# A change to a kernel

A Trainium2 kernel in raw Bass. Each change is traced through the code before it is run; then its result is given, and at the end why.

## The inputs

The reference program's inputs, by name, type and shape:

~~~text
x: float32 [384, 1024]
src: int32 [6144]
dst: int32 [6144]
edge_type_5: int32 [6144]
L0_gnn_edge_type_weights: float32 [4]
L0_gnn_wq: float32 [1024, 1024]
L0_gnn_bq: float32 [1024]
L0_gnn_wk: float32 [1024, 1024]
L0_gnn_bk: float32 [1024]
L0_gnn_wv: float32 [1024, 1024]
L0_gnn_bv: float32 [1024]
L0_gnn_wiq: float32 [1024, 1024]
L0_gnn_biq: float32 [1024]
L0_gnn_wik: float32 [1024, 1024]
L0_gnn_bik: float32 [1024]
L0_gnn_wiv: float32 [1024, 1024]
L0_gnn_biv: float32 [1024]
L0_gnn_wo: float32 [1024, 1024]
L0_gnn_bo: float32 [1024]
L0_ffn_gate_w: float32 [8, 1024]
L0_ffn_w1: float32 [8, 1024, 704]
L0_ffn_w2: float32 [8, 704, 1024]
L0_ffn_w3: float32 [8, 1024, 704]
~~~

## The kernel

This version passes the check below. Parts that the changes do not touch are left out, as marked.

~~~python
from contextlib import ExitStack
import concourse.bass as bass
from concourse import mybir
P = 128
F32 = mybir.dt.float32
F16 = mybir.dt.float16
BF16 = mybir.dt.bfloat16
I32 = mybir.dt.int32
ALU = mybir.AluOpType
ACT = mybir.ActivationFunctionType
AX = mybir.AxisListType
ds = bass.ds
W_SCALE = 64.0
# ... lines 14 to 16 left out
SLOTS = 6
def gnn_moe_kernel(nc, x_d, src_d, dst_d, etype_d, etw_d, wq, bq, wk, bk, wv, bv, wiq, biq,
                   wik, bik, wiv, biv, wo, bo, gate_w, w1, w2, w3, out_d):
    N, D = x_d.shape
    T = N // P
    KD = D // P
    E = src_d.shape[0]
    NB = E // P
# ... lines 25 to 27 left out
    FULL = HID // P
    HALF = HID - FULL * P
    NS = NE * HID // P
    CAP = 240
# ... lines 32 to 34 left out
    with ExitStack() as ctx:
        def sb(name, shape, dt=F32):
            return ctx.enter_context(nc.sbuf_tensor(name, shape, dt))
        def sem(name):
            return ctx.enter_context(nc.semaphore(name))
        bank = [ctx.enter_context(nc.psum_tensor(f"bank{i}", [P, 512], F32)) for i in range(8)]
        acc_bank = bank[2:4]
        score_bank = bank[4:6]
        t3_bank = [bank[6], bank[1]]
        pv_bank = [bank[7], bank[0]]
        ln_bank = bank[4:8]
# ... lines 46 to 48 left out
        xn = sb("xn", [P, T, D])
        xt = [sb("xt_hi", [P, KD, N], F16), sb("xt_lo", [P, KD, N], F16)]
        proj = {n: [sb(f"{n}t_hi", [P, KD, N], F16), sb(f"{n}t_lo", [P, KD, N], F16)] for n in "qkv"}
# ... lines 52 to 57 left out
        raw = [sb(f"raw{i}", [P, D]) for i in range(SLOTS)]
        wbt = [sb(f"w{b}", [P, 2, KD, P], F16) for b in range(3)]
        wb = [[w[:, h] for h in range(2)] for w in wbt]
        ybuf = [sb(f"y{b}", [P, N]) for b in range(2)]
        yv = sb("yv", [P, N])
        bias = sb("bias", [P, 7, KD])
# ... lines 64 to 74 left out
        mv = sb("mv", [P, T, 2])
        veps = sb("veps", [P, T])
        rstd = sb("rstd", [P, T])
# ... lines 78 to 84 stand in the diff
        edges_f = sb("edges_f", [NB, 4, P])
        edge = sb("edge", [P, 4, NB])
        keyb = sb("keyb", [P, NB, P])
        ot_room = keyb[:].rearrange("p b c -> p (b c)").bitcast(F16)
# ... lines 89 to 96 stand in the diff
        val_part = sb("val_part", [P, 4, NB])
# ... lines 98 to 103 stand in the diff
        sp_c = sb("sp_c", [P, 4])
        nsoft = sb("nsoft", [P, 4])
        def room(name, half, n):
            flat = proj[name][half][:].rearrange("p k n -> p (k n)").bitcast(F32)
            return [flat[:, N * i:N * (i + 1)] for i in range(n)]
        gate_n = sb("gate_n", [NE, D])
        gt = [sb("gt_hi", [P, KD, NE], F16), sb("gt_lo", [P, KD, NE], F16)]
# ... lines 111 to 115 left out
        before = sb("before", [P, NE, NE])
        after = sb("after", [P, NE, NE])
# ... lines 118 to 127 left out
        upper16 = sb("upper16", [P, P], F16)
# ... lines 129 to 144 left out
        slot_hot = [proj["v"][e // 2][:, 2 + 2 * (e % 2):4 + 2 * (e % 2), :].rearrange("p a n -> p (a n)")[:, 0:T * CAP]
# ... lines 146 to 148 left out
        xrows = [area(0), area(1)]
        staged = area(2)
        xn16 = xn[:].rearrange("p t d -> p (t d)").bitcast(F16)
# ... lines 152 to 158 stand in the diff
               xt[1][:].rearrange("p k n -> p (k n)").bitcast(F32)[:, 0:D], same[:]]
        high = [xrows[1][:, 0, :], xrows[1][:, 1, :], staged[:, 0, :]]
        neg16 = negmask[:].rearrange("p t n -> p (t n)").bitcast(F16)
        w2b = [[w[:].rearrange("p k c -> p (k c)") for w in wb[2]],
               [proj["q"][n][:].rearrange("p k n -> p (k n)")[:, 0:D] for n in range(2)]]
        mixed_w = [neg16[:, D * n:D * (n + 1)] for n in range(2)]
        last16 = [a.rearrange("p (s d) -> p s d", s=ST) for a in xg_flat[0]]
# ... lines 166 to 172 stand in the diff
        x_in = [sem(f"x_in{t}") for t in range(T)]
        edges_in = sem("edges_in")
        bias_in = sem("bias_in")
# ... lines 176 to 179 left out
        raw_in = [sem(f"raw_in{i}") for i in range(SLOTS)]
        out_done = sem("out_done")
        ident_ready = sem("ident_ready")
        consts = sem("consts")
# ... lines 184 to 187 left out
        shift_ready = sem("shift_ready")
        w_turned = sem("w_turned")
        w_half = sem("w_half")
        xn_ready = sem("xn_ready")
# ... lines 192 to 196 left out
        keys_compared = sem("keys_compared")
# ... lines 198 to 200 left out
        places_ready = sem("places_ready")
        mask_written = [sem(f"mask_written{c}") for c in range(2)]
# ... lines 203 to 205 left out
        w_landed = [sem(f"w_landed{b}") for b in range(3)]
        w_hi = sem("w_hi")
        w_lo = sem("w_lo")
        mm_done = sem("mm_done")
# ... lines 210 to 213 left out
        t3_turned = sem("t3_turned")
        t3_hi = sem("t3_hi")
# ... lines 216 to 262 left out
        last_split = sem("last_split")
        last_spread = sem("last_spread")
        high_in = [sem(f"high_in{t}") for t in range(T)]
# ... lines 266 to 273 stand in the diff
        WARM_UP = 24
        KEEP_UP = 26
# ... lines 276 to 330 left out
        def _(sp):
            for t in range(T):
                sp.dma_start(x[:, t, :], x_d[P * t:P * (t + 1), :]).then_inc(x_in[t], 16)
            outer = [(w, i) for w in (wq, wk, wv) for i in range(2)]
            inner_w = [(w, i) for i in range(2) for w, _ in inner]
            for k, (w, i) in enumerate(outer):
                sp.dma_start(raw[k][:], rows(w)[i]).then_inc(raw_in[k], 16)
# ... lines 338 to 348 stand in the diff
                w, i = block
                sp.dma_start(raw[k][:], rows(w)[base + i]).then_inc(raw_in[k], 16)
            for it in range(8):
                for k in range(6):
                    turn(it, k)
                    if it < 3:
                        load(k, outer[k], 2 * it + 2)
# ... lines 356 to 363 left out
            def mixed_up(s, n):
                slot, w = w1_slot[s] + n, (w1, w3)[n]
                dst = raw[slot][:].rearrange("p (k c) -> p k c", k=KD)
                for half, e, col in ((0, 2 * s, HID - HALF), (1, 2 * s + 1, 0)):
                    sp.dma_start(dst[:, :, HALF * half:HALF * (half + 1)],
                                 w[e].rearrange("(k p) c -> p k c", p=P)[:, :, col:col + HALF]
                                 ).then_inc(raw_in[slot], 16)
            def mixed_down(s):
                row = 2 * s * HID + HID - HALF
                sp.dma_start(raw[w2_slot[s]][:], w2_rows[row:row + P, :]).then_inc(raw_in[w2_slot[s]], 16)
            for k in range(2, 6):
                sp.wait_ge(w_lo, 6 * 8 + k + 1)
# ... lines 376 to 422 left out
            def load_w2(g, j):
                h, i = j // FULL, j % FULL
                slot = w2_slot[j % 2]
                sp.wait_ge(f_lo, l_before(g, 2, j))
                sp.dma_start(raw[slot][:], w2_rows[ds(2 * HID * g + (HID * h + HALF * h + P * i), P), :]
                             ).then_inc(raw_in[slot], 16)
            def sparse():
                with sp.Fori(0, NE // 2) as g:
                    for j in range(PT):
                        h, i = j // FULL, j % FULL
                        for n, w in enumerate((w1, w3)):
                            sp.wait_ge(f_lo, l_before(g, n, j))
# ... lines 435 to 438 left out
                for n in range(2 * T):
                    t, cols = n % T, slice(512 * (n // T), 512 * (n // T + 1))
                    sp.wait_ge(res_ready, n + 1)
                    sp.dma_start(out_d[P * t:P * (t + 1), cols], x[:, t, cols]).then_inc(out_done, 16)
                sp.wait_ge(out_done, 16 * 2 * T)
            choose(sp, nc.sync.engine, dense, sparse)
        @block.gpsimd
        def _(pool):
            steps = [0]
            def link(ins):
                steps[0] += 1
                ins.then_inc(pool_step, 1)
                pool.wait_ge(pool_step, steps[0])
            pool.memset(ident[:], 0.0)
# ... lines 453 to 471 stand in the diff
            pool.affine_select(out=after[:], in_=after[:], compare_op=ALU.is_gt, fill=0.0, base=0,
                               pattern=[[-1, NE], [1, NE]], channel_multiplier=0)
            pool.tensor_copy(spare[:], spare_i[:]).then_inc(consts, 1)
            pool.dma_start(mask_rows[1], masked[0][:].unsqueeze(1).to_broadcast([P, T, N])
                           ).then_inc(mask_written[1], 16)
            pool.wait_ge(edge_step, 1)
            for n in group_of:
# ... lines 479 to 482 left out
            pool.dma_start(mask_rows[0], negmask[:]).then_inc(mask_written[0], 16)
            pool.tensor_copy(iota[:], iota_i[:])
            for b in range(2):
                for hh in range(2):
                    pool.memset(k2_lo[b][hh][:], 0.0)
# ... lines 488 to 503 stand in the diff
            def stack_q(r):
                i = r % 2
# ... lines 506 to 521 left out
            for e in range(NE):
                ins = pool.tensor_copy(cwx[e], cw[:, :, e].unsqueeze(2).to_broadcast([P, T, P]))
            ins.then_inc(cwx_ready, 1)
# ... lines 525 to 527 left out
            def sparse():
# ... lines 529 to 541 left out
                for t in range(T):
                    pool.wait_ge(low_in[t], 16)
                    link(pool.tensor_scalar(low[t], low[t], wgt[0][:, t:t + 1], None, ALU.mult))
                    pool.tensor_tensor(x[:, t, :], x[:, t, :], low[t], ALU.add).then_inc(low_added, 1)
            choose(pool, nc.gpsimd.engine, lambda: None, sparse)
        @block.tensor
        def _(pe):
            def turn3(out_bank_, srcs):
                for j in range(3):
                    mm = pe.transpose(out_bank_[:, P * j:P * (j + 1)], srcs(j), ident[:])
                mm.then_inc(t3_turned, 1)
            def layer_norm_turns(c0, t):
                pe.wait_ge(xn_ready, (T if c0 else 0) + t + 1)
                for c in (2 * t, 2 * t + 1):
                    if c0 + c >= 4:
                        pe.wait_ge(t3_split, c0 + c - 3)
                    for j in range(4):
# ... lines 559 to 567 stand in the diff
                for k in ks:
                    for wi, ai in ((0, 0), (0, 1), (1, 0)):
# ... lines 570 to 572 left out
                if last:
                    mm.then_inc(mm_done, 1)
            def key_turns(n):
                pe.wait_ge(keyb_ready, n + 1)
                if n >= 2:
                    pe.wait_ge(keys_compared, n - 1)
                for j in range(4):
                    mm = pe.transpose(score_bank[n % 2][:, P * j:P * (j + 1)], keyb[:, 4 * group_of[n] + j, :], ident[:])
                mm.then_inc(keys_turned, 1)
            pe.wait_ge(ident_ready, 1)
# ... lines 583 to 606 stand in the diff
                product(acc_bank[0][:, cols], wb[0], [xt[0][:, :, cols], xt[1][:, :, cols]], range(KD), t == T - 1)
                if t == 1:
# ... lines 609 to 616 stand in the diff
            n = 0
# ... lines 618 to 624 stand in the diff
                        outer_unit(it, k)
                    for _ in range(keys_per_unit[it][k]):
# ... lines 627 to 631 left out
            def att_step(r, par, k, scores, tail, first):
# ... lines 633 to 647 left out
                if (k < 2 and tail) or (k >= 2 and scores):
                    kk = (k - 2) % 6
# ... lines 650 to 653 left out
                if (k < 3 and tail) or (k >= 3 and scores):
                    kk = (k - 3) % 6
# ... lines 656 to 931 left out
        def _(act):
            act.dma_start(edges_i[:, 0, :], src_d.rearrange("(b p) -> b p", p=P)).then_inc(edges_in, 16)
            act.dma_start(edges_i[:, 1, :], dst_d.rearrange("(b p) -> b p", p=P)).then_inc(edges_in, 16)
            act.dma_start(edges_i[:, 2, :], etype_d.rearrange("(b p) -> b p", p=P)).then_inc(edges_in, 16)
# ... lines 936 to 990 stand in the diff
            def att_step(r, par, k, scores, tail, first):
                a = 6 * r + (k - 6)
                if (k < 2 and tail) or (k >= 2 and scores):
                    kk = (k - 2) % 6
                    c = turn_count(r, f"P{kk}", first)
                    if not (first and k < 4):
                        act.wait_ge(pv_done, a - 3)
                    act.wait_ge(t3_turned, c + 1)
                    act.activation(pt[kk % 2][0][:].rearrange("p t c -> p (t c)"),
                                   turn_bank(f"P{kk}", first, r)[:, 0:N], ACT.Copy).then_inc(t3_hi, 1)
                if scores:
                    act.wait_ge(masked_max, a + 1)
                    act.activation(probs[k % 3][:], masked[k % 2][:], ACT.Exp, scale=-1.0,
                                   bias=negmax[:, k:k + 1], accum_out=rowsum[:, k:k + 1]).then_inc(prob_ready, 1)
            def value_part(r, par, first):
                c = turn_count(r, "V", first)
                act.wait_ge(t3_turned, c + 1)
                act.activation(v2[par][0][:].rearrange("p t c -> p (t c)"), turn_bank("V", first, r)[:, 0:N],
                               ACT.Copy).then_inc(t3_hi, 1)
            def output_part(r):
                c = turn_count(r, "O", False)
                act.wait_ge(t3_turned, c + 1)
                act.activation(ot[0][:, r - 2, :], turn_bank("O", False, r)[:, 0:N], ACT.Copy).then_inc(t3_hi, 1)
            def yi_part(it, k, b, y, scale, own_wait):
                if own_wait:
                    act.wait_ge(mm_done, 6 * it + (k + 1))
                act.activation(y, acc_bank[k % 2][:, 0:N], ACT.Identity, bias=b, scale=scale).then_inc(yi_ready, 1)
            def stack(count, parts):
                act.wait_ge(y_hi, count)
                act.activation(parts[1][DH:P, :], parts[0][DH:P, :], ACT.Copy).then_inc(stack_copied, 1)
# ... lines 1021 to 1062 left out
            def f_part(slot, landed, b, wait):
# ... lines 1064 to 1066 left out
                act.activation(wb[b][0][:].rearrange("p k c -> p (k c)"), raw[slot][:], ACT.Copy,
                               scale=W_SCALE).then_inc(f_hi, 1)
# ... lines 1069 to 1071 left out
            act.activation(gt[0][:].rearrange("p k e -> p (k e)"), acc_bank[1][:, 0:NE * KD], ACT.Copy,
                           scale=W_SCALE).then_inc(gate_hi, 1)
# ... lines 1074 to 1113 left out
            def landed(g, j, w):
                nth = FULL * g + (2 + j // 2)
# ... lines 1116 to 1126 left out
            def sparse():
# ... lines 1128 to 1159 left out
                for n in range(2 * ST):
# ... lines 1161 to 1165 left out
                    act.activation(last16[0][0:SR[st], st, 512 * half:512 * (half + 1)],
                                   out_bank[2 * st + half][0:SR[st], :],
                                   ACT.Copy, scale=W_BACK).then_inc(last_hi, 1)
            choose(act, nc.scalar.engine, dense, sparse)
        @block.vector
        def _(dve):
            counts = {}
            def link(ins, s):
                counts[s] = counts.get(s, 0) + 1
                ins.then_inc(s, 1)
                dve.wait_ge(s, counts[s])
            def var_of(t, n, chunks, step, base):
                dve.bn_aggr(mv[:, t, :], stats[:, t, 0:chunks].rearrange("p h s -> p (h s)")).then_inc(step, 1)
                dve.wait_ge(step, base + 1)
                dve.tensor_scalar(veps[:, t:t + 1], mv[:, t, 1:2], EPS, None, ALU.add).then_inc(step, 1)
# ... lines 1181 to 1186 left out
            def normed(n, t):
                dve.wait_ge(rstd_made, T * (n - 1) + t + 1)
                dve.tensor_scalar(xn[:, t, :], x[:, t, :], mv[:, t, 0:1], rstd[:, t:t + 1],
                                  ALU.subtract, ALU.mult).then_inc(xn_ready, 1)
            def layer_norm_lo(c0, hi0, t):
                for c in (2 * t, 2 * t + 1):
                    half = c % 2
                    part = (slice(None), slice(4 * half, 4 * half + 4), slice(P * t, P * (t + 1)))
                    lo_of_turn(c0 + c, hi0 + c + 1, ln_bank[c % 4][:].rearrange("p (k c) -> p k c", k=4),
                               xt[0][part], xt[1][part])
# ... lines 1197 to 1223 stand in the diff
            norm1_stats(2)
            shift_of(1)
            dve.wait_ge(edges_in, 48)
            dve.tensor_copy(edges_f[:, 0, :], edges_i[:, 0, :])
            dve.tensor_copy(edges_f[:, 1, :], edges_i[:, 1, :])
            link(dve.tensor_scalar(edges_f[:, 3, :], edges_i[:, 2, :], 0.0, 4.0, ALU.is_equal, ALU.mult), mask_step)
            link(dve.scalar_tensor_tensor(out=edges_f[:, 2, :], in0=edges_i[:, 2, :], scalar=-1.0,
                                          in1=edges_f[:, 3, :], op0=ALU.add, op1=ALU.add), mask_step)
            dve.scalar_tensor_tensor(out=edges_f[:, 3, :], in0=edges_i[:, 0, :], scalar=float(N),
# ... lines 1233 to 1244 stand in the diff
            dve.tensor_copy(bias[:].rearrange("p n r -> p (n r)"), pv_bank[0][:, 0:7 * KD]).then_inc(bias_ready, 1)
            dve.wait_ge(bias_ready, 1)
            link(dve.tensor_scalar(biasq[:], bias[:, 3, :], -0.125, None, ALU.mult), mask_step)
            def y_part(it, k, b, y, scale, hi_count=None, acc=None):
                if hi_count is None:
                    dve.wait_ge(mm_done, 6 * it + (k + 1))
                else:
                    dve.wait_ge(y_hi, hi_count)
                dve.tensor_scalar(y, (acc or acc_bank[k % 2])[:, 0:N], scale, b, ALU.mult, ALU.add
                                  ).then_inc(y_ready, 1)
            def y_lo(u1, hi_count, y, hi_part, lo_part):
                dve.wait_ge(y_ready, u1)
                dve.wait_ge(y_hi, hi_count)
# ... lines 1258 to 1276 stand in the diff
                                              op0=ALU.max, op1=ALU.add), mask_step)
                link(dve.tensor_scalar(nsoft[:], nsoft[:], -1.0, -1.0e-37, ALU.mult, ALU.min), mask_step)
                for k in range(4):
# ... lines 1280 to 1286 stand in the diff
                link(ins, mask_step)
                dve.tensor_tensor(val[:], val_part[:, 0, :], val_part[:, 2, :], ALU.add)
                dve.wait_ge(fill_ready, 1)
                for t in range(T):
                    ins = dve.scalar_tensor_tensor(out=negmask[:, t, P * t:P * (t + 1)], in0=ident[:],
                                                   scalar=nsoft[:, 3:4], in1=off_diag[:], op0=ALU.mult, op1=ALU.add)
                ins.then_inc(base_ready, 1)
            def outer_unit(it, k):
                n, i = k // 2, k % 2
                y_part(it, k, bias[:, n, i:i + 1] if isinstance(it, int) and it == 0 else bias[:, n, ds(2 * it + i, 1)],
                       ybuf[k % 2][:], W_BACK, 6 * it + (k + 1))
                y_lo(6 * it + (k + 1), 6 * it + (k + 1), ybuf[k % 2][:], proj["qkv"[n]][0][:, 2 * it + i, :],
                     proj["qkv"[n]][1][:, 2 * it + i, :])
# ... lines 1300 to 1315 stand in the diff
                tp = 1 - par
                if scores:
# ... lines 1318 to 1322 left out
                    if (k < 4 and tail) or k >= 4:
                        kk = (k - 4) % 6
                        dve.reciprocal(rinv[:, kk:kk + 1], rowsum[:, kk:kk + 1]).then_inc(inv_ready, 1)
                    dve.tensor_tensor_reduce(out=masked[k % 2][:], in0=score_bank[k % 2][:, 0:N],
                                             in1=negmask[:, k % 3, :], scale=1.0, scalar=3.0e38, op0=ALU.add,
                                             op1=ALU.min, accum_out=negmax[:, k:k + 1]).then_inc(masked_max, 1)
                if (k < 4 and tail) or (k >= 4 and scores):
                    kk = (k - 4) % 6
                    if not scores:
                        dve.wait_ge(prob_ready, a - 3)
                        dve.reciprocal(rinv[:, kk:kk + 1], rowsum[:, kk:kk + 1]).then_inc(inv_ready, 1)
# ... lines 1334 to 1338 left out
                if (k < 2 and tail) or (k >= 2 and scores):
                    kk = (k - 2) % 6
# ... lines 1341 to 1351 left out
            def inner_phase(r, it, i, att_on, tail):
                for m in range(3):
# ... lines 1354 to 1366 left out
                    elif m == 1:
                        dve.wait_ge(yi_ready, 3 * r + 2)
                        dve.wait_ge(y_hi, 2 * r + (U_INNER + 2))
                        for hh in range(2):
                            own = slice(DH * hh, DH * (hh + 1))
                            ins = dve.tensor_tensor(k2_lo[i][hh][own, :], ybuf[1][own, :], k2[i][own, :], ALU.subtract)
# ... lines 1373 to 1393 left out
            def residual(r):
                c = C_OUT + r
                dve.wait_ge(t3_turned, c + 1)
                part = x[:, :, P * r:P * (r + 1)]
# ... lines 1398 to 1440 left out
            for t in range(T):
                dve.tensor_tensor(cmp_a[:, t], cmp_a[:, t], before[:], ALU.mult)
                ins = dve.tensor_tensor(cmp_b[:, t], cmp_b[:, t], after[:], ALU.mult)
# ... lines 1444 to 1453 left out
            def slots():
# ... lines 1455 to 1461 left out
                for e in range(NE):
                    for t in range(T):
                        ins = dve.tensor_scalar(slot_hot[e][:, t, :], iota[:, 0:CAP], posm[:, t, e:e + 1], None,
                                                ALU.is_equal)
                ins.then_inc(hot_ready, 1)
            def tokens():
                dve.wait_ge(tok_made, 1)
                for st, rows_ in enumerate(SR):
                    part = (slice(0, rows_), slice(NE * st, NE * (st + 1)))
# ... lines 1471 to 1476 left out
            def picks():
# ... lines 1478 to 1480 left out
                for e in range(1, NE):
                    ins = dve.tensor_scalar(pos[:, :, e], pos[:, :, e], float(CAP * e), None, ALU.add)
                link(ins, slot_step)
                for n in range(2):
# ... lines 1485 to 1491 left out
                    ins = dve.tensor_reduce(wgt[n][:], spick[:], AX.X, ALU.add)
# ... lines 1493 to 1495 left out
            def step(s, par, nxt, e, mixed=None, own=True):
# ... lines 1497 to 1512 left out
                else:
# ... lines 1514 to 1523 left out
                    for h in range(2):
                        rows_ = slice(HALF * h, HALF * (h + 1))
                        ins = dve.tensor_tensor(hid[b][rows_, :], g3[b][rows_, :], cwb[2 * mixed + h][rows_, :], ALU.mult)
# ... lines 1527 to 1564 left out
            def sparse():
# ... lines 1566 to 1570 left out
                def mixed_result(t):
                    for half in range(2):
# ... lines 1573 to 1576 left out
                        part = x[:, t, 512 * half:512 * (half + 1)]
# ... lines 1578 to 1662 left out
~~~

## The check

Each version is built for the chip and then run in the instruction-level simulator with its race detector on. The run must end, and the outputs must be finite and agree with the reference within bounds. A version can fail by a data race, a semaphore race, a deadlock, NaN or inf, wrong values, a read of memory that it has not written, or a refusal by the build. The simulator fills memory that was never written with NaN and refuses most reads of bytes that still belong to an earlier tile.

## Change 1, to the kernel above

~~~diff
--- before.py
+++ after.py
@@ -78,7 +78,8 @@
         mhalf = sb("mhalf", [P, T])
         shift = sb("shift", [P, T])
         ident = sb("ident", [P, P])
-        upper = sb("upper", [P, P])
+        later_than = sb("later_than", [P, 4 * P])
+        upper = later_than[:, 0:P]
         iota_i = sb("iota_i", [P, N], I32)
         iota = sb("iota", [P, N], F16)
         edges_i = sb("edges_i", [NB, 3, P], I32)
@@ -89,8 +90,8 @@
         ot = [ot_room[:, KD * N * h:KD * N * (h + 1)].rearrange("p (k n) -> p k n", k=KD) for h in range(2)]
         later = sb("later", [P, NB])
         kept = sb("kept", [P, NB])
-        spare_i = sb("spare_i", [P, 1], I32)
-        spare = sb("spare", [P, 1])
+        spare_i = sb("spare_i", [P, 4], I32)
+        spare = sb("spare", [P, 4])
         key_off = sb("key_off", [P, NB])
         place = sb("place", [P, NB], I32)
         val = sb("val", [P, NB])
@@ -98,6 +99,7 @@
         off_diag = sb("off_diag", [P, P])
         over = keyb[:].rearrange("p b c -> p (b c)")[:, 0:T * N].rearrange("p (t n) -> p t n", t=T)
         same = sb("same", [P, 8 * P])
+        same16 = same[:].bitcast(F16)
         etw = sb("etw", [P, 4])
         sp_a = sb("sp_a", [P, 4])
         sp_b = sb("sp_b", [P, 4])
@@ -152,7 +154,6 @@
         xg_flat = [[xn16[:, 2048 * n:2048 * (n + 1)] for n in (0, 1)],
                    [xn16[:, 4096:6144], negmask[:].rearrange("p t n -> p (t n)").bitcast(F16)[:, 0:2048]]]
         row_flat = lambda a: a[:].rearrange("p k n -> p (k n)")[:, 0:2 * D].rearrange("p (h d) -> p h d", h=2)
-        wn_first = row_flat(proj["v"][0])
         wn = [xn16[:, 2 * D * n:2 * D * (n + 1)].rearrange("p (h d) -> p h d", h=2) for n in range(3)]
         xg = [[a[:, 0:KD * CAP].rearrange("p (k c) -> p k c", k=KD) for a in pair] for pair in xg_flat]
         low = [xt[0][:].rearrange("p k n -> p (k n)").bitcast(F32)[:, 0:D],
@@ -166,7 +167,7 @@
         last_hot = proj["v"][1][:, 4:6, :]
         early_sig = sb("early_sig", [P, T])
         tok_f = sb("tok_f", [P, NE * ST])
-        mask_dram = [nc.dram_tensor(f"edge_mask{c}", [N * N + P, 1], F32).ap() for c in range(2)]
+        mask_dram = [nc.dram_tensor(f"edge_mask{c}", [N * N + 4 * P, 1], F32).ap() for c in range(2)]
         mask_rows = [m[0:N * N, :].rearrange("(t p n) o -> p t (n o)", t=T, p=P) for m in mask_dram]
         xn_dram = nc.dram_tensor("normed_rows", [N, D], F32).ap()
         y_dram = nc.dram_tensor("expert_rows", [NE * CAP, D], F32).ap()
@@ -266,8 +267,12 @@
         block = ctx.enter_context(nc.Block())
         def flat(a):
             return a[:].rearrange("p t n -> p (t n)")
+        def on_pe(it, k, outer):
+            return outer and (k % 3 == 2 or (isinstance(it, int) and it == 0 and k < 2))
+        def nth_on_pe(it, k):
+            return k if isinstance(it, int) and it == 0 and k < 2 else 2 + 2 * it + k // 3
         def turned(k):
-            return k // 3 + (1 if k % 3 == 2 else 0)
+            return k // 3 - (7 if k % 3 == 2 else 0)
         keys_per_unit = [[0, 2, 1, 1, 1, 1], [1, 1, 1, 1, 1, 1]]
         GROUPS = NB // 4
         group_of = [n // 2 + (GROUPS // 2 if n % 2 else 0) for n in range(GROUPS)]
@@ -338,11 +343,10 @@
             def turn(it, k):
                 u = 6 * it + k
                 sp.wait_ge(w_lo, u + 1)
-                if u < 2:
+                if on_pe(it, k, it < 4):
                     return
-                if u >= 3:
-                    sp.wait_ge(mm_done, u - 2)
-                src = wn_first if u == 2 else wn[k % 3]
+                sp.wait_ge(mm_done, u - 2)
+                src = wn[k % 3]
                 sp.dma_start_transpose(wbt[k % 3][:].rearrange("p h k c -> p (h k) c"),
                                        src.rearrange("p h d -> p (h d)")).then_inc(w_landed[k % 3], 16)
             def load(k, block, base):
@@ -453,19 +457,19 @@
             link(pool.memset(mhalf[:], -0.5))
             pool.affine_select(out=ident[:], in_=ident[:], compare_op=ALU.not_equal, fill=1.0, base=0,
                                pattern=[[-1, P]], channel_multiplier=1).then_inc(ident_ready, 1)
-            pool.memset(upper[:], 1.0)
+            pool.memset(later_than[:], 1.0)
             pool.memset(before[:], 1.0)
             pool.memset(after[:], 1.0)
             pool.memset(masked[0][:], 0.0)
             pool.memset(negmask[:].rearrange("p t n -> p (t n)"), ABSENT).then_inc(fill_ready, 1)
-            pool.iota(spare_i[:], pattern=[[0, 1]], base=N * N, channel_multiplier=1)
+            pool.iota(spare_i[:], pattern=[[P, 4]], base=N * N, channel_multiplier=1)
             link(pool.iota(iota_i[:], pattern=[[1, N]], base=0, channel_multiplier=0))
             def rstd_of(t, step, count):
                 pool.wait_ge(step, count)
                 pool.tensor_tensor(rstd[:, t:t + 1], veps[:, t:t + 1], mhalf[:, t:t + 1], ALU.pow).then_inc(rstd_made, 1)
             for t in range(T):
                 rstd_of(t, norm_step, 4 * t + 4)
-            pool.affine_select(out=upper[:], in_=upper[:], compare_op=ALU.is_gt, fill=0.0, base=0,
+            pool.affine_select(out=upper, in_=upper, compare_op=ALU.is_gt, fill=0.0, base=0,
                                pattern=[[1, P]], channel_multiplier=-1)
             pool.affine_select(out=before[:], in_=before[:], compare_op=ALU.is_gt, fill=0.0, base=0,
                                pattern=[[1, NE], [-1, NE]], channel_multiplier=0)
@@ -488,16 +492,17 @@
             pool.memset(ones16[:], 1.0)
             link(pool.iota(ids_i[:], pattern=[[P, T]], base=1, channel_multiplier=1))
             pool.tensor_copy(ids[:], ids_i[:])
-            pool.tensor_copy(upper16[:], upper[:]).then_inc(consts, 1)
-            def write_batch(c, b):
-                pool.wait_ge(mask_written[c], 16 * (b % (NB // 2) + 1))
-                pool.indirect_dma_start(mask_dram[c], bass.IndirectOffsetOnAxis(ap=place[:, b:b + 1], axis=0),
-                                        val[:, b:b + 1], None).then_inc(mask_written[c], 16)
-            for n in range(0, GROUPS, 2):
-                pool.wait_ge(places_ready, n + 2)
+            pool.tensor_copy(upper16[:], upper).then_inc(consts, 1)
+            def write_group(c, s):
+                pool.wait_ge(places_ready, 2 * s + c + 1)
+                pool.wait_ge(mask_written[c], 16 * (4 * s + 1))
                 for j in range(4):
-                    for c in range(2):
-                        write_batch(c, 4 * group_of[n + c] + j)
+                    b = 4 * group_of[2 * s + c] + j
+                    pool.indirect_dma_start(mask_dram[c], bass.IndirectOffsetOnAxis(ap=place[:, b:b + 1], axis=0),
+                                            val[:, b:b + 1], None).then_inc(mask_written[c], 16)
+            for s in range(GROUPS // 2):
+                for c in range(2):
+                    write_group(c, s)
             for c, dst in enumerate((negmask[:], over)):
                 pool.wait_ge(mask_written[c], 16 * (NB // 2 + 1))
                 pool.dma_start(dst, mask_rows[c]).then_inc(mask_in, 16)
@@ -559,9 +564,9 @@
                         k = 4 * (c % 2) + j
                         mm = pe.transpose(ln_bank[c % 4][:, P * j:P * (j + 1)], xn[:, t, P * k:P * (k + 1)], ident[:])
                     mm.then_inc(t3_turned, 1)
-            def w_ready(it, k):
-                if isinstance(it, int) and it == 0 and k < 2:
-                    pe.wait_ge(w_lo, k + 1)
+            def w_ready(it, k, outer=False):
+                if on_pe(it, k, outer):
+                    pe.wait_ge(w_lo, 6 * it + (k + 1))
                 else:
                     pe.wait_ge(w_landed[k % 3], 32 * it + 16 * turned(k))
             def product(acc, w, act, ks, last):
@@ -583,24 +588,24 @@
             for _ in range(WARM_UP):
                 pe.transpose(bank[0][:, 0:P], ident[:], ident[:])
             layer_norm_turns(0, 0)
-            def weight_turns(u):
-                pe.wait_ge(raw_in[u], 16)
-                if u == 1:
-                    pe.wait_ge(w_lo, 1)
+            def weight_turns(it, k):
+                pe.wait_ge(raw_in[k], 16 * it + 16)
+                if not (isinstance(it, int) and it == 0 and k == 0):
+                    pe.wait_ge(w_lo, k if isinstance(it, int) and it == 0 and k < 3 else 6 * it + (k - 2))
                 for half in range(2):
                     for j in range(4):
-                        k = 4 * half + j
-                        mm = pe.transpose(bank[half][:, P * j:P * (j + 1)], raw[u][:, P * k:P * (k + 1)], ident[:])
+                        kk = 4 * half + j
+                        mm = pe.transpose(bank[half][:, P * j:P * (j + 1)], raw[k][:, P * kk:P * (kk + 1)], ident[:])
                     mm.then_inc(w_turned, 1)
-            weight_turns(0)
+            weight_turns(0, 0)
             layer_norm_turns(0, 1)
             pe.wait_ge(edges_f_ready, 1)
             for j in range(4):
                 mm = pe.transpose(acc_bank[1][:, 64 * j:64 * j + NB], edges_f[:, j, :], ident[0:NB, 0:NB])
             mm.then_inc(edges_turned, 1)
             layer_norm_turns(0, 2)
-            weight_turns(1)
-            w_ready(0, 0)
+            weight_turns(0, 1)
+            w_ready(0, 0, True)
             for t in range(T):
                 pe.wait_ge(t3_split, 2 * (t + 1))
                 cols = slice(P * t, P * (t + 1))
@@ -609,8 +614,12 @@
                     pe.wait_ge(bias_in, 16 * 7)
                     pe.transpose(pv_bank[0][:, 0:7 * KD], bias_rows[:],
                                  ident[0:7 * KD, 0:7 * KD]).then_inc(bias_turned, 1)
+            def turn_ahead(it, k):
+                if k % 3 == 0:
+                    weight_turns(it, k + 2)
             def outer_unit(it, k):
-                w_ready(it, k)
+                turn_ahead(it, k)
+                w_ready(it, k, True)
                 pe.wait_ge(y_hi, 6 * it + (k - 1))
                 pe.wait_ge(y_ready, 6 * it + (k - 1))
                 product(acc_bank[k % 2][:, 0:N], wb[k % 3], xt, range(KD), True)
@@ -618,7 +627,8 @@
             for it in range(2):
                 for k in range(1 - it, 6):
                     if it == 0 and k == 1:
-                        w_ready(0, 1)
+                        weight_turns(0, 2)
+                        w_ready(0, 1, True)
                         pe.wait_ge(edge_step, 2)
                         product(acc_bank[1][:, 0:N], wb[1], xt, range(KD), True)
                     else:
@@ -936,55 +946,61 @@
             act.dma_start(etw[:], etw_d.partition_broadcast(P)).then_inc(etw_in, 16)
             for n, b in enumerate((bq, bk, bv, biq, bik, biv, bo)):
                 act.dma_start(bias_rows[KD * n:KD * (n + 1), :], b.rearrange("(r p) -> r p", p=P)).then_inc(bias_in, 16)
+            def layer_norm_hi(c0, t):
+                for c in (2 * t, 2 * t + 1):
+                    half = c % 2
+                    act.wait_ge(t3_turned, c0 + c + 1)
+                    act.activation(xt[0][:, 4 * half:4 * half + 4, P * t:P * (t + 1)],
+                                   ln_bank[c % 4][:].rearrange("p (k c) -> p k c", k=4), ACT.Copy).then_inc(t3_hi, 1)
+            def w_turned_hi(it, k):
+                nth = nth_on_pe(it, k)
+                if not (isinstance(it, int) and it == 0 and k < 3):
+                    act.wait_ge(mm_done, 6 * it + (k - 2))
+                for half in range(2):
+                    act.wait_ge(w_turned, 2 * nth + (half + 1))
+                    ins = act.activation(wb[k % 3][0][:, 4 * half:4 * half + 4, :],
+                                         bank[half][:].rearrange("p (k c) -> p k c", k=4), ACT.Copy, scale=W_SCALE)
+                    ins.then_inc(w_half if half == 0 else w_hi, 1)
+            def w_part(it, k, outer=False):
+                if on_pe(it, k, outer):
+                    w_turned_hi(it, k)
+                    return
+                act.wait_ge(raw_in[k], 16 * it + 16)
+                if not (isinstance(it, int) and (6 * it + k < 5 or 6 * it + k == 26)):
+                    act.wait_ge(w_landed[k % 3], 32 * it + 16 * (turned(k) - 1))
+                act.activation(wn[k % 3][:, 0, :], raw[k][:], ACT.Copy, scale=W_SCALE).then_inc(w_hi, 1)
+            def shifted(t):
+                act.wait_ge(shift_ready, t)
+                act.activation(xn[:, t, :], x[:, t, :], ACT.Identity, bias=shift[:, t:t + 1],
+                               scale=rstd[:, t:t + 1]).then_inc(xn_ready, 1)
+            def w_ahead(it, k, outer=False):
+                w_part(it if k < 4 else it + 1, (k + 2) % 6, outer and (k < 4 or not (isinstance(it, int) and it == 3)))
+            layer_norm_hi(0, 0)
+            shifted(1)
+            w_turned_hi(0, 0)
+            shifted(2)
+            layer_norm_hi(0, 1)
+            layer_norm_hi(0, 2)
+            w_turned_hi(0, 1)
+            w_part(0, 2, True)
             act.wait_ge(etw_in, 16)
             act.activation(sp_a[:], etw[:], ACT.Abs).then_inc(soft_step, 1)
             act.wait_ge(soft_step, 1)
             act.activation(sp_b[:], sp_a[:], ACT.Exp, scale=-1.0).then_inc(soft_step, 1)
             act.wait_ge(soft_step, 2)
             act.activation(sp_c[:], sp_b[:], ACT.Ln, bias=1.0).then_inc(soft_step, 1)
-            def layer_norm_hi(c0, t):
-                for c in (2 * t, 2 * t + 1):
-                    half = c % 2
-                    act.wait_ge(t3_turned, c0 + c + 1)
-                    act.activation(xt[0][:, 4 * half:4 * half + 4, P * t:P * (t + 1)],
-                                   ln_bank[c % 4][:].rearrange("p (k c) -> p k c", k=4), ACT.Copy).then_inc(t3_hi, 1)
-            def w_part(it, k):
-                u = 6 * it + k
-                act.wait_ge(raw_in[k], 16 * it + 16)
-                if not (isinstance(u, int) and u < 5):
-                    act.wait_ge(w_landed[k % 3], 32 * it + 16 * (turned(k) - 1))
-                nat = wn_first if isinstance(u, int) and u == 2 else wn[k % 3]
-                act.activation(nat[:, 0, :], raw[k][:], ACT.Copy, scale=W_SCALE).then_inc(w_hi, 1)
-            def w_turned_hi(u):
-                for half in range(2):
-                    act.wait_ge(w_turned, 2 * u + half + 1)
-                    ins = act.activation(wb[u][0][:, 4 * half:4 * half + 4, :],
-                                         bank[half][:].rearrange("p (k c) -> p k c", k=4), ACT.Copy, scale=W_SCALE)
-                    ins.then_inc(w_half if half == 0 else w_hi, 1)
-            def shifted(t):
-                act.wait_ge(shift_ready, t)
-                act.activation(xn[:, t, :], x[:, t, :], ACT.Identity, bias=shift[:, t:t + 1],
-                               scale=rstd[:, t:t + 1]).then_inc(xn_ready, 1)
-            def w_ahead(it, k):
-                w_part(it if k < 4 else it + 1, (k + 2) % 6)
-            layer_norm_hi(0, 0)
-            shifted(1)
-            w_turned_hi(0)
-            shifted(2)
-            layer_norm_hi(0, 1)
-            layer_norm_hi(0, 2)
-            w_turned_hi(1)
             def y_part(it, k, n, b, dst, count, scale):
                 act.wait_ge(mm_done, 6 * it + (k + 1))
                 act.activation(dst, acc_bank[k % 2][:, 0:N], ACT.Identity, bias=b, scale=scale).then_inc(y_hi, 1)
             act.wait_ge(bias_ready, 1)
             for k in range(6):
-                w_ahead(0, k)
+                if k >= 1:
+                    w_ahead(0, k, True)
                 n, i = k // 2, k % 2
                 y_part(0, k, n, bias[:, n, i:i + 1], proj["qkv"[n]][0][:, i, :], k + 1, W_BACK)
             with act.Fori(1, 4) as it:
                 for k in range(6):
-                    w_ahead(it, k)
+                    w_ahead(it, k, True)
                     n, i = k // 2, k % 2
                     y_part(it, k, n, bias[:, n, ds(2 * it + i, 1)], proj["qkv"[n]][0][:, 2 * it + i, :],
                            6 * it + (k + 1), W_BACK)
@@ -1197,27 +1213,29 @@
             def lo_of_turn(c, hi_count, src, hi_part, lo_part):
                 dve.wait_ge(t3_hi, hi_count)
                 dve.tensor_tensor(lo_part, src, hi_part, ALU.subtract).then_inc(t3_split, 1)
-            def w_part(it, k):
-                u = 6 * it + k
-                nat = wn_first if isinstance(u, int) and u == 2 else wn[k % 3]
-                dve.wait_ge(w_hi, u + 1)
-                dve.scalar_tensor_tensor(out=nat[:, 1, :], in0=raw[k][:], scalar=W_SCALE, in1=nat[:, 0, :],
+            def w_turned_lo(it, k):
+                nth = nth_on_pe(it, k)
+                for half in range(2):
+                    dve.wait_ge(*((w_half, nth + 1) if half == 0 else (w_hi, 6 * it + (k + 1))))
+                    part = slice(4 * half, 4 * half + 4)
+                    ins = dve.scalar_tensor_tensor(out=wb[k % 3][1][:, part, :],
+                                                   in0=bank[half][:].rearrange("p (k c) -> p k c", k=4),
+                                                   scalar=W_SCALE, in1=wb[k % 3][0][:, part, :],
+                                                   op0=ALU.mult, op1=ALU.subtract)
+                ins.then_inc(w_lo, 1)
+            def w_part(it, k, outer=False):
+                if on_pe(it, k, outer):
+                    w_turned_lo(it, k)
+                    return
+                dve.wait_ge(w_hi, 6 * it + (k + 1))
+                dve.scalar_tensor_tensor(out=wn[k % 3][:, 1, :], in0=raw[k][:], scalar=W_SCALE, in1=wn[k % 3][:, 0, :],
                                          op0=ALU.mult, op1=ALU.subtract).then_inc(w_lo, 1)
-            def w_ahead(it, k):
-                w_part(it if k < 4 else it + 1, (k + 2) % 6)
+            def w_ahead(it, k, outer=False):
+                w_part(it if k < 4 else it + 1, (k + 2) % 6, outer)
             def shift_of(t):
                 dve.wait_ge(rstd_made, t + 1)
                 dve.scalar_tensor_tensor(out=shift[:, t:t + 1], in0=mv[:, t, 0:1], scalar=-1.0, in1=rstd[:, t:t + 1],
                                          op0=ALU.mult, op1=ALU.mult).then_inc(shift_ready, 1)
-            def w_turned_lo(u):
-                for half in range(2):
-                    dve.wait_ge(*((w_half, u + 1) if half == 0 else (w_hi, u + 1)))
-                    part = slice(4 * half, 4 * half + 4)
-                    ins = dve.scalar_tensor_tensor(out=wb[u][1][:, part, :],
-                                                   in0=bank[half][:].rearrange("p (k c) -> p k c", k=4),
-                                                   scalar=W_SCALE, in1=wb[u][0][:, part, :],
-                                                   op0=ALU.mult, op1=ALU.subtract)
-                ins.then_inc(w_lo, 1)
             norm1_stats(0)
             norm1_stats(1)
             normed(1, 0)
@@ -1233,12 +1251,13 @@
                                      in1=edges_i[:, 1, :], op0=ALU.mult, op1=ALU.add).then_inc(edges_f_ready, 1)
             shift_of(2)
             layer_norm_lo(0, 0, 0)
-            w_turned_lo(0)
+            w_turned_lo(0, 0)
             layer_norm_lo(0, 0, 1)
             dve.wait_ge(edges_turned, 1)
             dve.tensor_copy(edge[:, 3, :], acc_bank[1][:, 192:192 + NB]).then_inc(edge_step, 1)
             layer_norm_lo(0, 0, 2)
-            w_turned_lo(1)
+            w_turned_lo(0, 1)
+            w_part(0, 2, True)
             dve.tensor_copy(edge[:, 0:3, :], acc_bank[1][:, 0:192].rearrange("p (j b) -> p j b", j=3)[:, :, 0:NB]
                             ).then_inc(edge_step, 1)
             dve.wait_ge(bias_turned, 1)
@@ -1258,19 +1277,21 @@
                 dve.tensor_tensor(lo_part, y, hi_part, ALU.subtract).then_inc(y_split, 1)
             def compare_keys(n):
                 dve.wait_ge(keys_turned, n + 1)
-                if n >= 2:
-                    dve.wait_ge(keys_compared, n - 1)
+                if n >= 1:
+                    dve.wait_ge(keys_compared, n)
+                at = 0
                 for j in range(4):
-                    b = 4 * group_of[n] + j
-                    ins = dve.scalar_tensor_tensor(out=same[:, P * (4 * (n % 2) + j):P * (4 * (n % 2) + j + 1)], in0=score_bank[n % 2][:, P * j:P * (j + 1)],
-                                                   scalar=edge[:, 3, b:b + 1], in1=upper[:], op0=ALU.is_equal,
-                                                   op1=ALU.mult, accum_out=later[:, b:b + 1])
+                    b, width = 4 * group_of[n] + j, P * (4 - j)
+                    ins = dve.scalar_tensor_tensor(out=same16[:, at:at + width], in0=score_bank[n % 2][:, P * j:4 * P],
+                                                   scalar=edge[:, 3, b:b + 1], in1=later_than[:, 0:width],
+                                                   op0=ALU.is_equal, op1=ALU.mult, accum_out=later[:, b:b + 1])
+                    at += width
                 ins.then_inc(keys_compared, 1)
                 part = slice(4 * group_of[n], 4 * group_of[n] + 4)
                 dve.wait_ge(keys_compared, n + 1)
                 link(dve.scalar_tensor_tensor(out=kept[:, part], in0=later[:, part], scalar=0.5, in1=key_off[:, part],
                                               op0=ALU.is_lt, op1=ALU.mult), mask_step)
-                dve.tensor_scalar(place[:, part], kept[:, part], spare[:, 0:1], None, ALU.add).then_inc(places_ready, 1)
+                dve.tensor_tensor(place[:, part], kept[:, part], spare[:], ALU.add).then_inc(places_ready, 1)
             def edge_values():
                 dve.wait_ge(soft_step, 3)
                 link(dve.scalar_tensor_tensor(out=nsoft[:], in0=etw[:], scalar=0.0, in1=sp_c[:],
@@ -1280,7 +1301,8 @@
                     dve.tensor_scalar(val_part[:, k, :], edge[:, 2, :], float(k), nsoft[:, k:k + 1],
                                       ALU.is_equal, ALU.mult)
                 dve.wait_ge(consts, 1)
-                dve.tensor_scalar(key_off[:], edge[:, 3, :], spare[:, 0:1], None, ALU.subtract)
+                dve.tensor_tensor(key_off[:].rearrange("p (g j) -> p g j", j=4), edge[:, 3, :].rearrange("p (g j) -> p g j", j=4),
+                                  spare[:].unsqueeze(1).to_broadcast([P, GROUPS, 4]), ALU.subtract)
                 link(dve.tensor_scalar(off_diag[:], ident[:], 0.0, ABSENT, ALU.is_equal, ALU.mult), mask_step)
                 for k in (0, 2):
                     ins = dve.tensor_tensor(val_part[:, k, :], val_part[:, k, :], val_part[:, k + 1, :], ALU.add)
@@ -1300,16 +1322,17 @@
             c = 0
             for it in range(2):
                 for k in range(6):
-                    w_ahead(it, k)
                     if it == 0 and k == 0:
                         edge_values()
+                    else:
+                        w_ahead(it, k, True)
                     for _ in range(keys_per_unit[it][k]):
                         compare_keys(c)
                         c += 1
                     outer_unit(it, k)
             with dve.Fori(2, 4) as it:
                 for k in range(6):
-                    w_ahead(it, k)
+                    w_ahead(it, k, True)
                     outer_unit(it, k)
             def att_step(r, par, k, scores, tail, first):
                 a = 6 * r + (k - 6)
~~~

### Trace

1. Diff in order.
 - `later_than` [P,4P] replaces `upper`, which becomes its first P columns.
 - `spare_i` and `spare` go to [P,4]; `same16` is an F16 view of `same`; `wn_first` goes; `mask_dram` gets N*N+4P rows.
 - `on_pe`, `nth_on_pe` and a new `turned` arrive; sp `turn` skips units on the tensor engine.
 - Pool: memset, iota and select of the new shapes; `write_group` leaves four scatters in flight.
 - PE: `weight_turns(it, k)` through bank[0] and bank[1] for every outer k%3==2; `turn_ahead`.
 - ACT and DVE: `w_turned_hi`/`w_turned_lo` take (it, k); unit 2 is split early; the soft chain moves later; `compare_keys` spans the rest of its group.

2. Do the `w_landed[2]` counts agree? Units (0..3, 2) and (0..3, 5) make eight skipped DMA transposes. The first is (4,2): `32 * it + 16 * turned(k)` = 128 + 16*(0-7) = 16. Then (4,5): 128 + 16*(1-7) = 32, and (5,2): 160-112 = 48. ACT's reuse wait uses `turned(k) - 1`: (4,2) gives 0 and is exempted by `== 26`; (4,5) gives 16. Buffers 0 and 1 keep `k // 3`: (0,3) is 16, (1,0) is 32. The counts match the printed transposes.

3. Counts on the PE path. `nth_on_pe`: (0,0)=0, (0,1)=1, (0,2)=2, (0,5)=3, (1,2)=4, (3,5)=9. PE issues in exactly that order: two by hand, (0,2) before unit 1, (0,5) at the head of unit 3, (1,2) at the head of unit (1,0). Each gives two `w_turned`, one `w_half`, one `w_hi` and one `w_lo`. ACT waits `2 * nth + (half + 1)`, so (0,2) waits 5 and 6. DVE waits `w_half` nth+1 and `w_hi` 6*it+k+1, so 3 and 3. Units off this path also add one `w_hi` and one `w_lo`, in unit order, so these waits fit too.

4. Are bank[0] and bank[1] free when PE writes them? The wait is `k` for it=0, k<3, else `6 * it + (k - 2)`. (0,2) waits w_lo 2, the split of unit 1. (0,5) waits 3, the split of unit 2. (1,2) waits 6, unit 5. (3,5) waits 21, unit (3,2). The previous turn is always three units back (one back at the start), so both readers are finished: DVE's last half waits on ACT's `w_hi`. ACT and DVE also never share a bank: DVE reads half 0 after `w_half`, while ACT may be on half 1 in another bank. The Trainium skill (PSUM) makes a collision a matter of bank and quadrant, and these are separate banks.
 Attention later uses these banks as `t3_bank[1]` and `pv_bank[1]`, but PE itself passes `w_ready(3, 5, True)`, w_lo 24, first. Where `KEEP_UP` is used is left out.

5. Is wb[2] overwritten while a product reads it? ACT waits `mm_done` 6*it+k-2: (0,5) waits 3, unit 2 finished; (3,2) waits 18. DVE writes the low half only after ACT's increment. The product waits for w_lo of its own unit, which covers ACT's writes through DVE. At (4,2) sp waits `mm_done` u-2 = 24 before the DMA. Ordered throughout.

6. Raw slots: PE now reads raw[2] and raw[5]. sp reloads after `sp.wait_ge(w_lo, u + 1)`, which follows the turns. PE waits `16 * it + 16` on raw_in before reading: 16 for the first load, 32 for (1,2). The removed `wn_first` has no remaining user in printed lines, since unit 2 no longer goes through a row buffer. The first wn[2] write is at unit 26, long after xn row 2 was turned.

7. Is there a startup cycle? PE: weight_turns(0,1), unit 0, weight_turns(0,2) needing w_lo 2, then `w_ready(0, 1, True)` and edge_step 2. DVE: `w_turned_lo(0, 1)`, `w_part(0, 2, True)`, then the second edge_step. ACT: `w_turned_hi(0, 1)`, then `w_part(0, 2, True)` with no mm_done wait. PE turns unit 2 before it waits for edge_step, so DVE can advance. The soft chain follows on ACT and depends on nothing from DVE's `edge_values`, which waits soft_step 3.
 At unit 3, PE turns (0,5) on w_lo 3; w_landed[0] 16 needs w_lo 4, which DVE gives in w_ahead(0,1) before its key comparisons. Unit 5 needs w_lo 6: DVE at k=3 follows mm_done 3, and ACT waits the same 3. Middle trip it=2: (2,2) waits w_lo 12 and mm_done 12, both from unit 11. Last trip: (3,5) waits w_lo 21 at the head of unit (3,3). `w_ahead(3, 4)` and `(3, 5)` name (4,0), (4,1), off the PE path whatever `outer` is. No loop of waits is found.

8. Comparison arithmetic. Widths are 512, 384, 256, 128, offsets 0, 512, 896, 1152, end 1280 of `same16`'s 2048. The source `[:, P * j:4 * P]` starts at block j, so the strictly-upper first P columns of `later_than` face its own block and the ones face later blocks. `later` then counts later equal keys anywhere in the group, with sums up to 511 in F32. There is one PSUM input, `in1` is in SBUF, the output is F16 in SBUF, and `accum_out` is F32. Each group reuses `same16`: `dve.wait_ge(keys_compared, n)` for n >= 1 closes the overwrite. A builder objection to an F16 body beside an F32 accumulator is not shown.

9. Who fills `later_than` and `spare`? Pool memsets all 4P columns, then selects columns 0:P after a link; the `consts` increment on the spare copy follows and DVE waits for it in `edge_values`, before any comparison. `spare[p, j]` = N*N + 128j + p, at most N*N+511, inside the enlarged tensor. `key_off` subtracts spare[j] for b = 4g+j through [P, GROUPS, 4]; `place` adds the same [P,4] back. A kept edge gives its key, a dropped one its private spare row; all stay below 2^24, where the Trainium skill (VectorE) has fp32 integers exact.

10. Scatters. Four in flight on one tensor: can two hit one row? Within a group the kept keys are distinct by step 8 and spare rows are distinct across p and j, so no address repeats. The Trainium skill (DMA) says that the ordering a kernel author has between two DMAs is the completion semaphore, and none is needed among disjoint rows. Between groups, `16 * (4 * s + 1)`: s=0 waits 16 for the fill; s=1 waits 80, the fill plus four; s=5 waits 336. It is always the full total outstanding, so no partial count satisfies it early. The final wait is 16*(NB//2+1) = 400 with the 12 groups that `keys_per_unit` sums to (NB 48): 1+24 increments. `places_ready` 2s+c+1 matches n = 2s+c. A detector that took a scatter as touching the whole tensor would object; nothing printed says so.

11. Remaining places: space grows by about 1.6 KiB per partition, and the total cannot be formed. Later phases' uses of `w_landed[2]`, if any, are left out.

12. Weighing: no fault was met. The riskiest new access is the four concurrent scatters, closed by the group-wide `later` count and the four-column `spare`; next are the PSUM turns, closed by `6 * it + (k - 2)`. A pass is expected, with the remaining doubt on how overlapping scatters are judged and on unseen users of the banks.

Verdict before the run: it passes the check (chance of passing: 77 in 100).

### Result

The version passed the check. It also gave the right result on a Trainium2 chip.

## Why change 1 passed

A near version failed with a data race:

~~~text
RaceCondition: Single-core race (core 0)
WRITE(edge_mask0) without proper synchronization with prior op WRITE(edge_mask0) that updates mask_written0 to 128, but this WRITE only waited on mask_written0 >= 80. Both are SDMA packets (numbered per (queue, engine) ring, over the whole run, in the order their producers registered them): prior is packet #12 on SWDGE queue 0 (qPoolDynamic) engine 2; current is packet #13 on SWDGE queue 0 (qPoolDynamic) engine 2: same ring (engine 2), but no packet from #12 up to (not including) #13 carries DMB or WB, and a bit on the later packet itself orders nothing before it. Remedy: DMB or WB on the earl [cut]
[cut]
~~~

From that version to this one:

~~~diff
--- before.py
+++ after.py
@@ -91,6 +91,6 @@
         later = sb("later", [P, NB])
         kept = sb("kept", [P, NB])
-        spare_i = sb("spare_i", [P, 1], I32)
-        spare = sb("spare", [P, 1])
+        spare_i = sb("spare_i", [P, 4], I32)
+        spare = sb("spare", [P, 4])
         key_off = sb("key_off", [P, NB])
         place = sb("place", [P, NB], I32)
@@ -168,5 +168,5 @@
         early_sig = sb("early_sig", [P, T])
         tok_f = sb("tok_f", [P, NE * ST])
-        mask_dram = [nc.dram_tensor(f"edge_mask{c}", [N * N + P, 1], F32).ap() for c in range(2)]
+        mask_dram = [nc.dram_tensor(f"edge_mask{c}", [N * N + 4 * P, 1], F32).ap() for c in range(2)]
         mask_rows = [m[0:N * N, :].rearrange("(t p n) o -> p t (n o)", t=T, p=P) for m in mask_dram]
         xn_dram = nc.dram_tensor("normed_rows", [N, D], F32).ap()
@@ -463,5 +463,5 @@
             pool.memset(masked[0][:], 0.0)
             pool.memset(negmask[:].rearrange("p t n -> p (t n)"), ABSENT).then_inc(fill_ready, 1)
-            pool.iota(spare_i[:], pattern=[[0, 1]], base=N * N, channel_multiplier=1)
+            pool.iota(spare_i[:], pattern=[[P, 4]], base=N * N, channel_multiplier=1)
             link(pool.iota(iota_i[:], pattern=[[1, N]], base=0, channel_multiplier=0))
             def rstd_of(t, step, count):
@@ -1292,5 +1292,5 @@
                 link(dve.scalar_tensor_tensor(out=kept[:, part], in0=later[:, part], scalar=0.5, in1=key_off[:, part],
                                               op0=ALU.is_lt, op1=ALU.mult), mask_step)
-                dve.tensor_scalar(place[:, part], kept[:, part], spare[:, 0:1], None, ALU.add).then_inc(places_ready, 1)
+                dve.tensor_tensor(place[:, part], kept[:, part], spare[:], ALU.add).then_inc(places_ready, 1)
             def edge_values():
                 dve.wait_ge(soft_step, 3)
@@ -1302,5 +1302,6 @@
                                       ALU.is_equal, ALU.mult)
                 dve.wait_ge(consts, 1)
-                dve.tensor_scalar(key_off[:], edge[:, 3, :], spare[:, 0:1], None, ALU.subtract)
+                dve.tensor_tensor(key_off[:].rearrange("p (g j) -> p g j", j=4), edge[:, 3, :].rearrange("p (g j) -> p g j", j=4),
+                                  spare[:].unsqueeze(1).to_broadcast([P, GROUPS, 4]), ALU.subtract)
                 link(dve.tensor_scalar(off_diag[:], ident[:], 0.0, ABSENT, ALU.is_equal, ALU.mult), mask_step)
                 for k in (0, 2):
~~~

The riskiest place is `write_group`. After `places_ready` it waits once on `mask_written[c]`, for `16 * (4 * s + 1)`, and then issues four scatters into one `mask_dram[c]` with nothing between them. The removed `write_batch` waited before every scatter, and that protected the single spare column in the earlier passing kernel.

Without those waits, the four must not share a row. Kept edges do not: `later` now counts equal keys in the rest of the group, so only a key's last edge in the group is kept. Dropped edges do not: `pattern=[[P, 4]]` gives slot j of partition p its own row N*N + 128j + p.

The near version had one spare column, so two dropped edges of a group on the same partition both addressed N*N + p. Its message fits: 80 is the wait of s=1, and 128 = 16 + 7*16 is that group's third scatter. The later write is likely the fourth, which would reach 144; the message names no batch. The diff between the versions changes only the spare rows, their use and the tensor's size.

The deciding rule is in the message and in the Trainium skill's DMA page: being on the same engine ring does not order two DMAs, and the order that a kernel author has is the wait on the completion semaphore. `mask_rows` stops at N*N, so the printed code reads no spare row back; no run of the near version on a chip is shown.

The trace in hindsight. Step 10 decided it, with steps 8 and 9 supplying distinct kept keys and private spare rows. The private spare rows are exactly what separates the near version from this one.

One step is false. Step 11 says "about 1.6 KiB"; the printed shapes add 1,536 bytes for `later_than` and 12 each for `spare_i` and `spare`, 1,560 bytes or about 1.5 KiB. Nothing rested on it.

The pass settles in the checker step 10's doubt about a scatter taken as touching the whole tensor, and step 8's about an F16 body beside an F32 accumulator. Steps 4 and 11 left later users of bank[0], bank[1] and `w_landed[2]` to lines not printed.

To carry over. When waits between indirect scatters are dropped so that several are in flight, check that every index of the batch is distinct, including the dummy rows that receive dropped elements.
